# A change to a kernel

A Trainium2 kernel in Tile for eight cores. Each change is traced through the code before it is run; then its result is given, and at the end why.

## The inputs

From the reference program:

~~~python
kernel_name = 'mk_decoder_postln_d1_seqx_r4_506d6e'
~~~

The reference program's inputs, by name, type and shape, before any split over the cores:

~~~text
x: bfloat16 [32, 128, 256]
ctx_1024: bfloat16 [32, 128, 256]
L0_attn_W_xproj: bfloat16 [96, 256]
L0_attn_W_dt: bfloat16 [256, 64]
L0_attn_b_dt: bfloat16 [256]
L0_attn_A_log: bfloat16 [256, 16]
L0_xattn_Wq: bfloat16 [256, 256]
L0_xattn_Wk: bfloat16 [256, 256]
L0_xattn_Wv: bfloat16 [256, 256]
L0_xattn_Wo: bfloat16 [256, 256]
L0_xattn_ln_gamma: bfloat16 [256]
L0_xattn_ln_beta: bfloat16 [256]
L0_ffn_Wg: bfloat16 [256, 8]
L0_ffn_W1: bfloat16 [8, 256, 1024]
L0_ffn_b1: bfloat16 [8, 1024]
L0_ffn_W2: bfloat16 [8, 1024, 256]
L0_ffn_b2: bfloat16 [8, 256]
~~~

## The kernel

This version passes the check below.

~~~python
import contextlib
import itertools
import concourse.bass as bass
import concourse.tile as tile
from concourse import mybir
BF = mybir.dt.bfloat16
F32 = mybir.dt.float32
ALU = mybir.AluOpType
ACT = mybir.ActivationFunctionType
AX = mybir.AxisListType
ALL = ("core_a", "core_b", "hbm")
GROUPS = [list(range(8))]
P = 128
NB = 4
D = 256
NS = 16
NH = 16
NE = 8
FF = 1024
KTOP = 1024
EPS = 1e-5
def input_shard_spec():
    return {
        "x": (ALL, None, None),
        "ctx_1024": (ALL, None, None),
    }
def kernel(tc: tile.TileContext, ins: dict, outs: list) -> None:
    nc = tc.nc
    with contextlib.ExitStack() as st:
        build(tc, nc, ins, outs[0], st)
def build(tc, nc, ins, out, st):
    ET = mybir.EngineType
    pid = nc.sync.partition_id()
    pid_v = nc.vector.partition_id()
    cp = st.enter_context(tc.sbuf_pool(name="const", bufs=1))
    wp = st.enter_context(tc.sbuf_pool(name="work", bufs=2))
    sp = st.enter_context(tc.sbuf_pool(name="small", bufs=4))
    dp = st.enter_context(tc.tile_pool(name="dram", bufs=1, space=bass.MemoryType.DRAM))
    ps = st.enter_context(tc.psum_pool(name="ps", bufs=2))
    man = contextlib.ExitStack()
    man.enter_context(tc.manual_schedule(engines={ET.PE, ET.Activation, ET.DVE, ET.Pool, ET.SP}))
    def psum_dbx():
        return ps.tile([P, 512], F32, name="dbx", tag="dbx", bufs=3)
    def psum_y():
        return ps.tile([P, 256], F32, name="yacc", tag="yacc", bufs=1)
    def psum_big():
        return ps.tile([P, 512], F32, name="big", tag="big", bufs=3)
    def psum_sm(shape, dt=F32):
        return ps.tile(shape, dt, name="sm", tag="sm", bufs=1)
    ones = cp.tile([P, P], BF, name="ones")
    nc.vector.memset(ones[:], 1.0)
    ident = cp.tile([P, P], BF, name="ident")
    nc.gpsimd.affine_select(
        out=ident[:], in_=ones[:], compare_op=ALU.is_equal, fill=0.0, base=0, pattern=[[-1, P]], channel_multiplier=1
    )
    def transpose(dst, src, n):
        nc.tensor.transpose(dst, src, ident[0:n, 0:n])
    warm = ps.tile([P, P], F32, name="warm", tag="yacc", bufs=1)
    for _ in range(28):
        nc.tensor.matmul(warm[:], ones[:], ones[:], start=True, stop=True)
    x_g = [cp.tile([P, 2, D], BF, name=f"x_sb{g}") for g in range(2)]
    x_sb = [x_g[b // 2][:, b % 2] for b in range(NB)]
    xr = ins["x"][:].rearrange("b t d -> t b d")
    wx_n = cp.tile([96, D], BF, name="wx_n")
    nc.scalar.dma_start(out=wx_n[:], in_=ins["L0_attn_W_xproj"][:])
    nc.sync.dma_start(out=x_g[0][:], in_=xr[:, 0:2])
    wdt_n = cp.tile([P, 2, 64], BF, name="wdt_n")
    nc.scalar.dma_start(out=wdt_n[:], in_=ins["L0_attn_W_dt"][:].rearrange("(k p) r -> p k r", p=P))
    alog = cp.tile([P, 2, NS], BF, name="alog")
    nc.sync.dma_start(out=alog[:], in_=ins["L0_attn_A_log"][:].rearrange("(k p) n -> p k n", p=P))
    vec_n = cp.tile([6, P], BF, name="vec_n")
    nc.scalar.dma_start(out=vec_n[0:2, :], in_=ins["L0_attn_b_dt"][:].rearrange("(k p) -> k p", p=P))
    nc.scalar.dma_start(out=vec_n[2:4, :], in_=ins["L0_xattn_ln_gamma"][:].rearrange("(k p) -> k p", p=P))
    nc.scalar.dma_start(out=vec_n[4:6, :], in_=ins["L0_xattn_ln_beta"][:].rearrange("(k p) -> k p", p=P))
    nc.sync.dma_start(out=x_g[1][:], in_=xr[:, 2:4])
    c_sb = cp.tile([P, NB, D], BF, name="c_sb")
    nc.sync.dma_start(out=c_sb[:], in_=ins["ctx_1024"][:].rearrange("b t d -> t b d"))
    w_n = {}
    for nm in ("Wk", "Wv", "Wq", "Wo"):
        w_n[nm] = cp.tile([P, 2, D], BF, name="n_" + nm)
    def load_w(nm):
        nc.sync.dma_start(out=w_n[nm][:], in_=ins["L0_xattn_" + nm][:].rearrange("(k p) d -> p k d", p=P))
    negA = cp.tile([P, 2, NS], F32, name="negA")
    nc.scalar.activation(negA[:], alog[:], ACT.Exp)
    wxT = cp.tile([P, 2, 96], BF, name="wxT")
    t = psum_sm([P, 2, 96], BF)
    for k in range(2):
        transpose(t[:, k], wx_n[:, k * P : (k + 1) * P], 96)
    nc.vector.tensor_copy(wxT[:], t[:])
    xT = cp.tile([P, 2, NB, P], BF, name="xT")
    for g in range(2):
        t = psum_big()[:].bitcast(BF).rearrange("p (k b l) -> p k b l", k=4, b=2)[:, 0:2]
        for bb in range(2):
            for k in range(2):
                transpose(t[:, k, bb], x_sb[2 * g + bb][:, k * P : (k + 1) * P], P)
        nc.vector.tensor_copy(xT[:, :, 2 * g : 2 * g + 2], t)
    wdtT = cp.tile([64, 2, P], BF, name="wdtT")
    t = psum_sm([64, 2, P], BF)
    for k in range(2):
        transpose(t[:, k], wdt_n[:, k, :], P)
    nc.vector.tensor_copy(wdtT[:], t[:])
    vT_ps = psum_sm([P, 6], BF)
    transpose(vT_ps[:], vec_n[:], 6)
    vT = cp.tile([P, 6], F32, name="vT")
    nc.vector.tensor_copy(vT[:], vT_ps[:])
    xTf = xT[:].rearrange("p k b l -> p k (b l)")
    dtl = cp.tile([64, NB * P], BF, name="dtl")
    pl = psum_big()
    for k in range(2):
        nc.tensor.matmul(pl[0:64, :], wxT[:, k, 0:64], xTf[:, k, :], start=(k == 0), stop=(k == 1))
    nc.vector.tensor_copy(dtl[:], pl[0:64, :])
    pz = [psum_dbx(), psum_dbx()]
    delta_t = [cp.tile([P, NB, P], BF, name=f"delta{dt}") for dt in range(2)]
    delta = [[delta_t[dt][:, 2 * g : 2 * g + 2] for dt in range(2)] for g in range(2)]
    for dt in range(2):
        nc.tensor.matmul(pz[dt][:], wdtT[:, dt, :], dtl[:], start=True, stop=True)
        nc.scalar.activation(
            delta_t[dt][:].rearrange("p b l -> p (b l)"), pz[dt][:], ACT.Softplus, bias=vT[:, dt : dt + 1]
        )
    nc.scalar.preload_act_table_set("natural_log_exp_and_others")
    def act_e(*args, **kw):
        return nc.scalar.activation(*args, **kw).ins
    pb = psum_sm([P, NB, NS])
    for b in range(NB):
        for k in range(2):
            nc.tensor.matmul(pb[:, b, :], xT[:, k, b], wxT[:, k, 64:80], start=(k == 0), stop=(k == 1))
    b_tok = cp.tile([P, NB, NS], BF, name="b_tok")
    nc.vector.tensor_copy(b_tok[:], pb[:])
    pc = psum_big()
    for k in range(2):
        nc.tensor.matmul(pc[0:16, :], wxT[:, k, 80:96], xTf[:, k, :], start=(k == 0), stop=(k == 1))
    cT = cp.tile([16, NB, P], BF, name="cT")
    nc.vector.tensor_copy(cT[:].rearrange("n b l -> n (b l)"), pc[0:16, :])
    u = [cp.tile([P, D], BF, name=f"u{b}") for b in range(NB)]
    c_dram = dp.tile([NB, NS, P], BF, name="c_dram")
    bdiag = [[None] * 4 for _ in range(NB)]
    def make_u(b):
        t = psum_sm([P, D], BF)
        for dt in range(2):
            transpose(t[:, dt * P : (dt + 1) * P], delta[b // 2][dt][:, b % 2, :], P)
        nc.vector.tensor_tensor(u[b][:], t[:], x_sb[b], ALU.mult)
    def make_bdiag(b, c, eng):
        bd = wp.tile([P, 4, P], BF, name="bdiag", tag="bdiag", bufs=8)
        bsrc = b_tok[:, b, c * 4 : c * 4 + 4].unsqueeze(2).to_broadcast([P, 4, P])
        if eng is nc.gpsimd:
            nc.gpsimd.affine_select(
                out=bd[:], in_=bsrc, compare_op=ALU.is_equal, fill=0.0, base=0, pattern=[[0, 4], [-1, P]], channel_multiplier=1
            )
        else:
            eng.tensor_tensor(bd[:], ident[:].unsqueeze(1).to_broadcast([P, 4, P]), bsrc, ALU.mult)
        bdiag[b][c] = bd
    a_t = {}
    def make_a_tile(g, dt, c):
        a = cp.tile([P, 2, 4, P], BF, name="a", tag=f"a{dt}{c}")
        nc.gpsimd.memset(a[:, :, :, 0:1], 0.0)
        a_t[g, dt, c] = a
    def exp_a(g, dt, n):
        act_e(
            a_t[g, dt, n // 4][:, :, n % 4, 1:P],
            delta[g][dt][:, :, 1:P],
            ACT.Exp,
            scale=negA[:, dt, n : n + 1],
        )
    for dt in range(2):
        for c in range(4):
            make_a_tile(0, dt, c)
    nc.vector.tensor_scalar(negA[:], negA[:], -1.0, None, ALU.mult)
    make_u(0)
    make_bdiag(0, 0, nc.vector)
    for c in range(1, 4):
        make_bdiag(0, c, nc.gpsimd)
    for n in range(4):
        exp_a(0, 0, n)
    for b in range(1, NB):
        make_u(b)
    c_bc = []
    def load_cbc(b):
        cb = cp.tile([P, NS * P], BF, name="c_bc", tag="cbc", bufs=2)
        nc.sync.dma_start(
            out=cb[:], in_=c_dram[b].rearrange("n l -> (n l)").unsqueeze(0).to_broadcast([P, NS * P])
        )
        c_bc.append(cb)
    nc.sync.dma_start(out=c_dram[:].rearrange("b n l -> n b l"), in_=cT[:])
    load_w("Wk")
    load_cbc(0)
    load_w("Wv")
    load_w("Wq")
    load_cbc(1)
    load_w("Wo")
    wg = cp.tile([P, 2, NE], BF, name="wg")
    nc.sync.dma_start(out=wg[:], in_=ins["L0_ffn_Wg"][:].rearrange("(k p) e -> p k e", p=P))
    wgc = cp.tile([P, 2, 1], BF, name="wgc")
    nc.sync.dma_start(
        out=wgc[:], in_=ins["L0_ffn_Wg"][:].rearrange("(k p) e -> p k e", p=P)[:, :, bass.ds(pid, 1)]
    )
    b1_n = cp.tile([64, P], BF, name="b1_n")
    nc.sync.dma_start(out=b1_n[:], in_=ins["L0_ffn_b1"][:].rearrange("e (f p) -> (e f) p", p=P))
    b2_sb = cp.tile([NE, D], BF, name="b2_sb")
    nc.sync.dma_start(out=b2_sb[:], in_=ins["L0_ffn_b2"][:])
    w1 = []
    w2 = []
    for e in range(NE):
        t1 = cp.tile([P, 2, FF], BF, name=f"w1_{e}")
        nc.sync.dma_start(out=t1[:], in_=ins["L0_ffn_W1"][e].rearrange("(k p) f -> p k f", p=P))
        t2 = cp.tile([P, 8, D], BF, name=f"w2_{e}")
        nc.sync.dma_start(out=t2[:], in_=ins["L0_ffn_W2"][e].rearrange("(k p) d -> p k d", p=P))
        w1.append(t1)
        w2.append(t2)
        if e == 3:
            load_cbc(2)
    load_cbc(3)
    hm = cp.tile([P, 8], BF, name="hm")
    nc.gpsimd.affine_select(
        out=hm[:], in_=ones[:, 0:8], compare_op=ALU.is_ge, fill=0.0, base=0, pattern=[[-16, 8]], channel_multiplier=1
    )
    nc.gpsimd.affine_select(
        out=hm[:], in_=hm[:], compare_op=ALU.is_ge, fill=0.0, base=15, pattern=[[16, 8]], channel_multiplier=-1
    )
    qsc = cp.tile([P, 4], F32, name="qsc")
    nc.gpsimd.tensor_scalar(qsc[:], vT[:, 2:6], 0.25, None, ALU.mult)
    iota_p = cp.tile([P, 1], F32, name="iota_p")
    nc.gpsimd.iota(iota_p[:], pattern=[[0, 1]], base=0, channel_multiplier=1, allow_small_or_imprecise_dtypes=True)
    nhalf = cp.tile([P, 1], F32, name="nhalf")
    nc.gpsimd.memset(nhalf[:], -0.5)
    eps_t = cp.tile([P, 1], F32, name="eps_t")
    nc.gpsimd.memset(eps_t[:], EPS)
    last_exp = [None]
    def ln_stats(src, late=False):
        stt = sp.tile([P, 6], F32, name="bnst")
        nc.vector.bn_stats(stt[:], src)
        mv = sp.tile([P, 2], F32, name="bnmv")
        nc.vector.bn_aggr(mv[:], stt[:])
        rs = sp.tile([P, 2], F32, name="rstd")
        if late:
            nc.gpsimd.tensor_scalar(rs[:, 1:2], mv[:, 1:2], EPS, None, ALU.add)
            nc.gpsimd.tensor_tensor(rs[:, 0:1], rs[:, 1:2], nhalf[:], ALU.pow)
        else:
            act_e(rs[:, 1:2], mv[:, 1:2], ACT.Ln, bias=eps_t[:])
            last_exp[0] = act_e(rs[:, 0:1], rs[:, 1:2], ACT.Exp, scale=-0.5)
        return mv, rs
    def ln_nmr(mr):
        mv, rs = mr
        nm = sp.tile([P, 2], F32, name="nm")
        nc.scalar.activation(nm[:, 1:2], mv[:, 0:1], ACT.Copy, scale=-1.0)
        nc.scalar.activation(nm[:, 0:1], nm[:, 1:2], ACT.Copy, scale=rs[:, 0:1])
        return nm
    def ln_apply_act(dst, src, mr, nm):
        nc.scalar.activation(dst, src, ACT.Identity, scale=mr[1][:, 0:1], bias=nm[:, 0:1])
    def ln_apply(dst, src, mr):
        mv, rs = mr
        nc.vector.tensor_scalar(dst, src, mv[:, 0:1], rs[:, 0:1], ALU.subtract, ALU.mult)
    wT = {}
    def make_wT(nm):
        wT[nm] = cp.tile([P, 2, D], BF, name="T_" + nm)
        t = psum_big()[:].bitcast(BF).rearrange("p (k d) -> p k d", k=4)[:, 0:2]
        for ki in range(2):
            for ko in range(2):
                transpose(t[:, ki, ko * P : (ko + 1) * P], w_n[nm][:, ko, ki * P : (ki + 1) * P], P)
        nc.vector.tensor_copy(wT[nm][:], t)
    kmask = {}
    v_aug = {}
    def kv(b):
        t = psum_sm([P, 2, P], BF)
        for k in range(2):
            transpose(t[:, k], c_sb[:, b, k * P : (k + 1) * P], P)
        cTb = wp.tile([P, 2, P], BF, name="cTb")
        nc.scalar.copy(cTb[:], t[:])
        yield
        pk = psum_big()
        for k in range(2):
            nc.tensor.matmul(pk[:, 0:D], cTb[:, k], wT["Wk"][:, k], start=(k == 0), stop=(k == 1))
        for k in range(2):
            nc.tensor.matmul(pk[:, D : 2 * D], cTb[:, k], wT["Wv"][:, k], start=(k == 0), stop=(k == 1))
        yield
        mr = ln_stats(pk[:, 0:D])
        va = cp.tile([P, NH, 17], BF, name=f"vaug{b}")
        nc.gpsimd.memset(va[:, :, 16:17], 1.0)
        nc.vector.tensor_copy(va[:, :, 0:16], pk[:, D : 2 * D].rearrange("p (h d) -> p h d", h=NH))
        v_aug[b] = va
        yield
        kn = wp.tile([P, D], BF, name="kn")
        ln_apply(kn[:], pk[:, 0:D], mr)
        t = psum_sm([P, 2, P], BF)
        for k in range(2):
            transpose(t[:, k], kn[:, k * P : (k + 1) * P], P)
        kT = wp.tile([P, 2, P], BF, name="kT", bufs=2)
        if b < 2:
            yield
        for k in range(2):
            if b < 2:
                nc.vector.tensor_scalar(
                    kT[:, k], t[:, k], vT[:, 2 + k : 3 + k], vT[:, 4 + k : 5 + k], ALU.mult, ALU.add
                )
            else:
                nc.scalar.activation(
                    kT[:, k], t[:, k], ACT.Identity, scale=vT[:, 2 + k : 3 + k], bias=vT[:, 4 + k : 5 + k]
                )
        if b >= 2:
            yield
        km = cp.tile([P, 2, 8, P], BF, name="kmask", bufs=2)
        kmask[b] = km
        def mask_part(k, q):
            nc.gpsimd.tensor_tensor(
                km[:, k, q * 4 : q * 4 + 4],
                kT[:, k].unsqueeze(1).to_broadcast([P, 4, P]),
                hm[:, q * 4 : q * 4 + 4].unsqueeze(2).to_broadcast([P, 4, P]),
                ALU.mult,
            )
        mask_part(0, 0)
        mask_part(0, 1)
        yield
        mask_part(1, 0)
        mask_part(1, 1)
        yield
    negm = []
    for i in range(2):
        nm_t = cp.tile([P, P], BF, name=f"negm{i}")
        nc.gpsimd.memset(nm_t[:], 0.0)
        negm.append(nm_t)
    x2m12 = cp.tile([P, 2, D], BF, name="x2m12")
    x2m0 = cp.tile([P, D], BF, name="x2m0")
    x2m3 = cp.tile([P, D], BF, name="x2m3")
    x2m = [x2m0[:], x2m12[:, 0], x2m12[:, 1], x2m3[:]]
    xm = [cp.tile([P, 2, P], BF, name=f"xm{b}") for b in range(NB)]
    x2T = [cp.tile([P, 2, P], BF, name=f"x2T{b}") for b in range(NB)]
    pys = {}
    pd = {}
    def dbx(j):
        b, dt, ng = j // 8, (j % 8) // 4, j % 4
        pd[j] = psum_dbx()
        nc.tensor.matmul(
            pd[j][:],
            u[b][:, dt * P : (dt + 1) * P],
            bdiag[b][ng][:].rearrange("p n l -> p (n l)"),
            start=True,
            stop=True,
        )
    hcs = {}
    def ymm(b, q):
        dt, g2 = q // 2, q % 2
        if q == 0:
            pys[b] = psum_y()
            nc.tensor.matmul(pys[b][:], ident[:], x_sb[b], start=True, stop=True)
        for n in range(8):
            nc.tensor.matmul(
                pys[b][:, dt * P : (dt + 1) * P],
                hcs[b, q][:, n * P : (n + 1) * P],
                ident[:],
                start=False,
                stop=(g2 == 1 and n == 7),
                skip_group_check=True,
            )
    POOL_HC = {(b, q) for b in range(3) for q in (0, 1, 2)} | {(3, 0)}
    def stage1(b):
        for q in range(4):
            dt, g2 = q // 2, q % 2
            h = wp.tile([P, 8 * P], BF, name="h", bufs=2)
            for g in range(2):
                j = b * 8 + q * 2 + g
                nc.vector.tensor_tensor_scan(
                    h[:, g * 512 : (g + 1) * 512],
                    a_t[b // 2, dt, g2 * 2 + g][:, b % 2].rearrange("p n l -> p (n l)"),
                    pd[j][:],
                    0.0,
                    ALU.mult,
                    ALU.add,
                )
                if 0 < j < 30:
                    dbx(j + 2)
                if g == 0:
                    hc = wp.tile([P, 8 * P], BF, name="hc", bufs=3)
                    hcs[b, q] = hc
                    if q >= 2:
                        ymm(b, q - 2)
                sl = slice(g * 512, (g + 1) * 512)
                if (b, q) in POOL_HC:
                    nc.gpsimd.tensor_tensor(
                        hc[:, sl], h[:, sl], c_bc[b][:, g2 * 1024 + g * 512 : g2 * 1024 + (g + 1) * 512], ALU.mult
                    )
                elif g == 1:
                    nc.vector.tensor_tensor(hc[:], h[:], c_bc[b][:, g2 * 1024 : (g2 + 1) * 1024], ALU.mult)
                yield
        ymm(b, 2)
        ymm(b, 3)
        yield
    def attention(b):
        x1 = wp.tile([P, D], BF, name="x1")
        mr = ln_stats(pys[b][:], late=(b == 3))
        nm = ln_nmr(mr) if 3 > b >= 1 else None
        yield
        if 3 > b >= 1:
            ln_apply_act(x1[:], pys[b][:], mr, nm)
        else:
            ln_apply(x1[:], pys[b][:], mr)
        t = psum_sm([P, 2, P], BF)
        for k in range(2):
            transpose(t[:, k], x1[:, k * P : (k + 1) * P], P)
        x1T = wp.tile([P, 2, P], BF, name="x1T")
        nc.scalar.copy(x1T[:], t[:])
        pq = psum_big()[:, 0:D]
        for k in range(2):
            nc.tensor.matmul(pq, x1T[:, k], wT["Wq"][:, k], start=(k == 0), stop=(k == 1))
        yield
        mr = ln_stats(pq, late=(b == 3))
        nm = ln_nmr(mr) if 3 > b >= 1 else None
        yield
        qn = wp.tile([P, D], BF, name="qn")
        if 3 > b >= 1:
            ln_apply_act(qn[:], pq, mr, nm)
        else:
            ln_apply(qn[:], pq, mr)
        t = psum_sm([P, 2, P], BF)
        for k in range(2):
            transpose(t[:, k], qn[:, k * P : (k + 1) * P], P)
        qT = wp.tile([P, 2, P], BF, name="qT")
        for k in range(2):
            nc.scalar.activation(
                qT[:, k], t[:, k], ACT.Identity, scale=qsc[:, k : k + 1], bias=qsc[:, 2 + k : 3 + k]
            )
        mx = sp.tile([P, NH], F32, name="mx")
        def smax(c):
            s_ps = psum_big()
            nc.tensor.matmul(
                s_ps[:],
                qT[:, c // 2],
                kmask[b][:, c // 2, (c % 2) * 4 : (c % 2) * 4 + 4, :].rearrange("p h k -> p (h k)"),
                start=True,
                stop=True,
            )
            return s_ps
        def smax2(c, s_ps):
            nc.vector.tensor_reduce(
                mx[:, c * 4 : (c + 1) * 4], s_ps[:].rearrange("p (h k) -> p h k", h=4), AX.X, ALU.max
            )
        s0 = smax(0)
        s1 = smax(1)
        yield
        smax2(0, s0)
        s2 = smax(2)
        smax2(1, s1)
        s3 = smax(3)
        yield
        smax2(2, s2)
        smax2(3, s3)
        ngm = negm[b % 2]
        nc.vector.tensor_scalar(ngm[:, 0:NH], mx[:], -1.0, None, ALU.mult)
        t = psum_sm([P, P], BF)
        transpose(t[:], ngm[:], P)
        mT = wp.tile([P, P], BF, name="mT")
        nc.scalar.copy(mT[:], t[:])
        ats_ = {}
        def st_exp(c):
            st_ps = psum_big()
            for hh in range(4):
                h = c * 4 + hh
                o = st_ps[:, hh * P : (hh + 1) * P]
                nc.tensor.matmul(o, kmask[b][:, c // 2, h % 8, :], qT[:, c // 2], start=True, stop=False)
                nc.tensor.matmul(o, ident[:, h : h + 1].to_broadcast([P, P]), mT[:], start=False, stop=True)
            at = wp.tile([P, 512], BF, name="at", bufs=2)
            act_e(at[:], st_ps[:], ACT.Exp)
            ats_[c] = at
        yield
        st_exp(0)
        st_exp(1)
        yield
        pctx = psum_big()[:, 0 : NH * 17].rearrange("p (h d) -> p h d", h=NH)
        def ctx(c):
            for hh in range(4):
                h = c * 4 + hh
                nc.tensor.matmul(
                    pctx[:, h, :], ats_[c][:, hh * P : (hh + 1) * P], v_aug[b][:, h, :], start=True, stop=True
                )
        ctx(0)
        st_exp(2)
        ctx(1)
        st_exp(3)
        yield
        ctx(2)
        ctx(3)
        yield
        rc = sp.tile([P, NH, 1], F32, name="rc")
        nc.vector.reciprocal(rc[:], pctx[:, :, 16:17])
        cn = wp.tile([P, NH, 16], BF, name="cn")
        nc.vector.tensor_tensor(cn[:], pctx[:, :, 0:16], rc[:].to_broadcast([P, NH, 16]), ALU.mult)
        t = psum_sm([P, 2, P], BF)
        cnf = cn[:].rearrange("p h d -> p (h d)")
        for k in range(2):
            transpose(t[:, k], cnf[:, k * P : (k + 1) * P], P)
        cnT = wp.tile([P, 2, P], BF, name="cnT")
        nc.scalar.copy(cnT[:], t[:])
        po = psum_big()[:, 0:D]
        nc.tensor.matmul(po, ident[:], x1[:], start=True, stop=False)
        for k in range(2):
            nc.tensor.matmul(po, cnT[:, k], wT["Wo"][:, k], start=False, stop=(k == 1))
        yield
        mr = ln_stats(po, late=(b == 3))
        nm = ln_nmr(mr) if 3 > b >= 1 else None
        yield
        x2 = wp.tile([P, D], BF, name="x2")
        if 3 > b >= 1:
            ln_apply_act(x2[:], po, mr, nm)
        else:
            ln_apply(x2[:], po, mr)
        t = psum_sm([P, 2, P], BF)
        for k in range(2):
            transpose(t[:, k], x2[:, k * P : (k + 1) * P], P)
        nc.scalar.copy(x2T[b][:], t[:])
        gather_x2(b)
        yield
    wgr = cp.tile([P, 2, P], BF, name="wgr")
    rng = cp.tile([P, 1], F32, name="rng")
    def route_setup():
        for k in range(2):
            nc.vector.tensor_copy(wgr[:, k], wgc[:, k].to_broadcast([P, P]))
        pn = psum_sm([P, 1])
        for k in range(2):
            nc.tensor.matmul(pn[:], wgr[:, k], wgc[:, k], start=(k == 0), stop=(k == 1))
        phalf = cp.tile([P, 1], F32, name="phalf")
        nc.gpsimd.memset(phalf[:], 0.5)
        nc.vector.tensor_scalar(rng[:], pn[:], 1e-20, None, ALU.add)
        nc.gpsimd.tensor_tensor(rng[:], rng[:], phalf[:], ALU.pow)
    b1T = cp.tile([P, 64], F32, name="b1T")
    def make_b1T():
        t = psum_sm([P, 64], BF)
        transpose(t[:], b1_n[:], 64)
        nc.vector.tensor_copy(b1T[:], t[:])
    R2 = 32.0 * 1.02
    s_all = [cp.tile([P, 2, 512], F32, name=f"s_all{b}") for b in range(NB)]
    s_loc = [cp.tile([P, NE], F32, name=f"s_loc{b}") for b in range(NB)]
    ev = {}
    def gather_x2(b):
        ev[b] = wp.tile([P, 8, 2 * P], BF, name="ev", tag="ev", bufs=2)
        with tc.collective(replica_groups=GROUPS, shared_outs=[ev[b][:]], sems=1) as cc:
            inc = cc.remote_dma_broadcast_einops(
                ev[b][:],
                x2T[b][:].rearrange("p k t -> p (k t)"),
                remote_sem=cc.sems[0],
                repeat="R p f -> S p R f",
            )
            cc.wait_inc(cc.sems[0], inc, acquire=[ev[b][:]], expected_ns=3500)
    def logits(b, engs):
        for half in range(2):
            pr = psum_big()
            for k in range(2):
                nc.tensor.matmul(
                    pr[:].rearrange("p (r t) -> p r t", r=4),
                    wgr[:, k],
                    ev[b][:, half * 4 : (half + 1) * 4, k * P : (k + 1) * P],
                    start=(k == 0),
                    stop=(k == 1),
                )
            if engs[half] is nc.scalar:
                nc.scalar.copy(s_all[b][:, half], pr[:])
            else:
                nc.vector.tensor_copy(s_all[b][:, half], pr[:])
    def mix(b):
        for k in range(2):
            nc.vector.tensor_copy(
                xm[b][:, k].rearrange("p (r t) -> p r t", r=8), ev[b][:, :, bass.ds(pid_v * 16 + k * P, 16)]
            )
        yield
        t = psum_sm([P, 2, P], BF)
        for k in range(2):
            transpose(t[:, k], xm[b][:, k], P)
        nc.scalar.copy(x2m[b], t[:].rearrange("p k t -> p (k t)"))
        pl = psum_sm([P, NE])
        for k in range(2):
            nc.tensor.matmul(pl[:], xm[b][:, k], wg[:, k], start=(k == 0), stop=(k == 1))
        yield
        nc.vector.tensor_copy(s_loc[b][:], pl[:])
        yield
    o_sb = {}
    def make_o(b):
        o = cp.tile([P, NE, D], BF, name=f"o{b}")
        o_sb[b] = [o[:, e] for e in range(NE)]
    def psum_ffn():
        return psum_dbx()
    def ffn_single(b):
        make_o(b)
        prev = None
        pend = []
        def flush():
            while pend:
                dst, po = pend.pop()
                nc.vector.tensor_copy(dst, po[:, 0:D])
        def l1(e, hf, hid):
            ph = psum_ffn()
            for f4 in range(4):
                f = hf * 4 + f4
                for k in range(2):
                    nc.tensor.matmul(
                        ph[:, f4 * P : (f4 + 1) * P],
                        w1[e][:, k, f * P : (f + 1) * P],
                        xm[b][:, k],
                        start=(k == 0),
                        stop=(k == 1),
                    )
            for f4 in range(4):
                f = hf * 4 + f4
                nc.scalar.activation(
                    hid[:, f], ph[:, f4 * P : (f4 + 1) * P], ACT.Gelu, bias=b1T[:, e * 8 + f : e * 8 + f + 1]
                )
        def l2(e, hid):
            po = psum_ffn()
            for f in range(8):
                nc.tensor.matmul(po[:, 0:D], hid[:, f], w2[e][:, f], start=(f == 0), stop=(f == 7))
            pend.append((o_sb[b][e], po))
        for e in range(NE):
            hid = wp.tile([P, 8, P], BF, name="hid", bufs=2)
            l1(e, 0, hid)
            flush()
            yield
            l1(e, 1, hid)
            if prev is not None:
                l2(*prev)
            prev = (e, hid)
            yield
        flush()
        l2(*prev)
        yield
        flush()
        yield
    thr = cp.tile([P, NE, 1], F32, name="thr")
    tstate = {}
    junk = cp.tile([P, 1024], mybir.dt.uint8, name="junk")
    def thr_begin(r):
        if r == 0:
            lo = cp.tile([P, 1], F32, name="lo0")
            nc.vector.tensor_scalar(lo[:], rng[:], -R2 / 2, None, ALU.mult)
            tstate["lo"] = lo
        step = cp.tile([P, 1], F32, name=f"step{r}")
        nc.vector.tensor_scalar(step[:], rng[:], R2 / (128.0 ** (r + 1)), None, ALU.mult)
        tp = cp.tile([P, 1], F32, name=f"tp{r}")
        nc.vector.scalar_tensor_tensor(tp[:], iota_p[:], step[:, 0:1], tstate["lo"][:], ALU.mult, ALU.add)
        tstate["step"], tstate["tp"] = step, tp
        tstate["cnt"] = cp.tile([P, NB], F32, name=f"cnt{r}")
    def thr_count(b, act=False):
        src = s_all[b][:].rearrange("p h t -> p (h t)")
        dst = tstate["cnt"][:, b : b + 1]
        if act:
            ntp = cp.tile([P, 1], F32, name="ntp", bufs=2)
            nc.vector.tensor_scalar(ntp[:], tstate["tp"][:], -1.0, None, ALU.mult)
            junk2 = cp.tile([P, 1024], BF, name="junk2")
            sg = cp.tile([P, 1], F32, name="sg", bufs=2)
            nc.scalar.activation(junk2[:], src, ACT.Sign, bias=ntp[:], accum_out=sg[:])
            nc.vector.tensor_scalar(dst, sg[:], 0.5, 512.0, ALU.mult, ALU.add)
        else:
            nc.vector.tensor_scalar(junk[:], src, tstate["tp"][:, 0:1], 0.0, ALU.is_ge, ALU.add, accum_out=dst)
    def thr_end(r):
        cs = cp.tile([P, 1], F32, name=f"cs{r}")
        nc.vector.tensor_reduce(cs[:], tstate["cnt"][:], AX.X, ALU.add)
        ind = cp.tile([P, 1], BF, name=f"ind{r}")
        nc.vector.tensor_scalar(ind[:], cs[:], float(KTOP) - 0.5, None, ALU.is_ge)
        pj = psum_sm([P, 1])
        nc.tensor.matmul(pj[:], ones[:], ind[:], start=True, stop=True)
        jm = cp.tile([P, 1], F32, name=f"jm{r}")
        nc.vector.tensor_scalar(jm[:], pj[:], -1.0, 0.0, ALU.add, ALU.max)
        lo2 = cp.tile([P, 1], F32, name=f"lo{r + 1}")
        nc.vector.scalar_tensor_tensor(lo2[:], jm[:], tstate["step"][:, 0:1], tstate["lo"][:], ALU.mult, ALU.add)
        tstate["lo"] = lo2
    gm = cp.tile([P, NB, NE], F32, name="gm")
    gmb = cp.tile([P, NB, NE], BF, name="gmb")
    gt = cp.tile([P, NB, NE], F32, name="gt")
    msk = cp.tile([P, NB, NE], F32, name="msk")
    def thresholds():
        for r in range(1, 3):
            thr_begin(r)
            for b in range(4):
                thr_count(b, act=b >= 2)
            thr_end(r)
        with tc.collective(replica_groups=GROUPS, shared_outs=[thr[:]], sems=1) as cc:
            inc = cc.remote_dma_broadcast_einops(
                thr[:], tstate["lo"][:], remote_sem=cc.sems[0], repeat="R p f -> S p R f"
            )
            cc.wait_inc(cc.sems[0], inc, acquire=[thr[:]], expected_ns=600)
    def gate_vals(b):
        nc.scalar.activation(gt[:, b], s_loc[b][:], ACT.Tanh, scale=0.5)
        nc.vector.tensor_scalar(gt[:, b], gt[:, b], 0.5, 0.5, ALU.mult, ALU.add)
    def gates():
        for b in (1, 2, 3, 0):
            nc.vector.tensor_tensor(msk[:, b], s_loc[b][:], thr[:].rearrange("p e o -> p (e o)"), ALU.is_ge)
        nc.vector.tensor_tensor(gm[:], gt[:], msk[:], ALU.mult)
        nc.vector.tensor_copy(gmb[:], gm[:])
    NSP = 3
    upper = cp.tile([P, P], BF, name="upper")
    nc.gpsimd.affine_select(
        out=upper[:], in_=ones[:], compare_op=ALU.is_ge, fill=0.0, base=0, pattern=[[1, P]], channel_multiplier=-1
    )
    iota_s = cp.tile([P, P], BF, name="iota_s")
    nc.gpsimd.iota(
        iota_s[:], pattern=[[1, P]], base=1, channel_multiplier=0, allow_small_or_imprecise_dtypes=True
    )
    posm = cp.tile([P, NSP, NE], F32, name="posm")
    cnt_i = cp.tile([1, 1], mybir.dt.int32, name="cnt_i")
    def ranks():
        mskb = cp.tile([P, NB, NE], BF, name="mskb")
        nc.vector.tensor_copy(mskb[:], msk[:])
        pr = psum_sm([P, 4, NE])
        nc.tensor.matmul(pr[:, 0:3], upper[:], mskb[:, 1:4], start=True, stop=True)
        nc.tensor.matmul(
            pr[:, 1:3], ones[:], mskb[:, 1:2].to_broadcast([P, 2, NE]), start=False, stop=True, skip_group_check=True
        )
        nc.tensor.matmul(pr[:, 2:3], ones[:], mskb[:, 2:3], start=False, stop=True, skip_group_check=True)
        nc.vector.tensor_tensor(posm[:], pr[:, 0:3], msk[:, 1:4], ALU.mult)
        pc = psum_sm([P, NE])
        for b in range(1, 4):
            nc.tensor.matmul(pc[:], ones[:], mskb[:, b], start=(b == 1), stop=(b == 3))
        cm = cp.tile([P, 1], F32, name="cm")
        nc.vector.tensor_reduce(cm[:], pc[:], AX.X, ALU.max)
        nc.vector.tensor_copy(cnt_i[:], cm[0:1, :])
    accs = []
    def acc_start():
        a12 = psum_dbx()
        a3 = psum_y()
        accs.extend([a12[:, 0:D], a12[:, D : 2 * D], a3[:]])
        nc.tensor.matmul(a12[:], ident[:], x2m12[:].rearrange("p b d -> p (b d)"), start=True, stop=True)
        nc.tensor.matmul(a3[:], ident[:], x2m3[:], start=True, stop=True)
        for i in range(NSP):
            b = i + 1
            t = psum_sm([NE, P], BF)
            transpose(t[:], gmb[:, b], P)
            gmT = wp.tile([NE, P], BF, name="gmT")
            nc.vector.tensor_copy(gmT[:], t[:])
            nc.tensor.matmul(accs[i], gmT[:], b2_sb[:], start=False, stop=True, skip_group_check=True)
    def sparse_pass(r):
        if r == 0:
            pos = posm
        else:
            pos = cp.tile([P, NSP, NE], F32, name=f"posm{r}")
            nc.vector.tensor_scalar(pos[:], posm[:], -128.0 * r, None, ALU.add)
        for e in range(NE):
            pt = wp.tile([P, NSP, P], BF, name="pt", bufs=2)
            for i in range(NSP):
                nc.vector.tensor_scalar(pt[:, i], iota_s[:], pos[:, i, e : e + 1], None, ALU.is_equal)
            pg = psum_dbx()
            for k in range(2):
                for i in range(NSP):
                    nc.tensor.matmul(
                        pg[:, k * P : (k + 1) * P],
                        x2m[i + 1][:, k * P : (k + 1) * P],
                        pt[:, i],
                        start=(i == 0),
                        stop=(i == NSP - 1),
                    )
            for i in range(NSP):
                nc.tensor.matmul(
                    pg[:, 256:257], pt[:, i], gmb[:, i + 1, e : e + 1], start=(i == 0), stop=(i == NSP - 1)
                )
            xe = wp.tile([P, 2, P], BF, name="xe")
            nc.scalar.copy(xe[:].rearrange("p k t -> p (k t)"), pg[:, 0:256])
            gs = sp.tile([P, 1], F32, name="gs")
            nc.vector.tensor_copy(gs[:], pg[:, 256:257])
            tp = psum_sm([P, NSP, P], BF)
            for i in range(NSP):
                transpose(tp[:, i], pt[:, i], P)
            ptT = wp.tile([P, NSP, P], BF, name="ptT")
            nc.vector.tensor_copy(ptT[:], tp[:])
            hid = wp.tile([P, 8, P], BF, name="hid", bufs=2)
            for hf in range(2):
                ph = psum_big()
                for f4 in range(4):
                    f = hf * 4 + f4
                    for k in range(2):
                        nc.tensor.matmul(
                            ph[:, f4 * P : (f4 + 1) * P],
                            w1[e][:, k, f * P : (f + 1) * P],
                            xe[:, k],
                            start=(k == 0),
                            stop=(k == 1),
                        )
                for f4 in range(4):
                    f = hf * 4 + f4
                    nc.scalar.activation(
                        hid[:, f], ph[:, f4 * P : (f4 + 1) * P], ACT.Gelu, bias=b1T[:, e * 8 + f : e * 8 + f + 1]
                    )
            po = psum_big()
            for f in range(8):
                nc.tensor.matmul(po[:, 0:D], hid[:, f], w2[e][:, f], start=(f == 0), stop=(f == 7))
            oe = wp.tile([P, D], BF, name="oe")
            nc.vector.tensor_scalar(oe[:], po[:, 0:D], gs[:], None, ALU.mult)
            for i in range(NSP):
                nc.tensor.matmul(
                    accs[i],
                    ptT[:, i],
                    oe[:],
                    start=False,
                    stop=True,
                    skip_group_check=True,
                )
    def combine(b):
        t = psum_sm([NE, P], BF)
        transpose(t[:], gmb[:, b], P)
        gmT = wp.tile([NE, P], BF, name="gmT")
        nc.vector.tensor_copy(gmT[:], t[:])
        pr = psum_big()[:, 0:D]
        nc.tensor.matmul(pr, ident[:], x2m[b], start=True, stop=False)
        nc.tensor.matmul(pr, gmT[:], b2_sb[:], start=False, stop=False)
        for e in range(NE):
            dg = wp.tile([P, P], BF, name="dg", bufs=3)
            nc.vector.tensor_scalar(dg[:], ident[:], gm[:, b, e : e + 1], None, ALU.mult)
            nc.tensor.matmul(pr, dg[:], o_sb[b][e], start=False, stop=(e == NE - 1))
        finish(b, pr)
    outr = out[:].rearrange("(R b) (r t) d -> b R t r d", b=NB, t=16)
    def finish(b, src):
        mr = ln_stats(src, late=True)
        x3 = wp.tile([P, D], BF, name="x3")
        ln_apply(x3[:], src, mr)
        fin = wp.tile([P, 8, D], BF, name="fin", tag="ev", bufs=2)
        with tc.collective(replica_groups=GROUPS, shared_outs=[fin[:]], sems=1) as cc:
            inc = cc.remote_dma_broadcast_einops(fin[:], x3[:], remote_sem=cc.sems[0], repeat="R p f -> S p R f")
            cc.wait_inc(cc.sems[0], inc, acquire=[fin[:]], expected_ns=3500)
        for R in range(8):
            nc.sync.dma_start(out=outr[b, R], in_=fin[R * 16 : (R + 1) * 16])
    def adv(g, n=1):
        for _ in range(n):
            if next(g, "end") == "end":
                return False
        return True
    def acts(lst):
        for f in lst:
            f()
            yield
    def exp_iter(g):
        for dt in range(2):
            for n in range(NS):
                if g == 0 and dt == 0 and n < 4:
                    continue
                if g == 1 and n % 4 == 0:
                    make_a_tile(1, dt, n // 4)
                exp_a(g, dt, n)
                yield
    ex0 = exp_iter(0)
    ex1 = exp_iter(1)
    kvg = [kv(b) for b in range(NB)]
    mx = [mix(b) for b in range(NB)]
    atg = [attention(b) for b in range(NB)]
    def bd(b, c):
        return lambda: make_bdiag(b, c, nc.gpsimd)
    def kvs(b):
        return lambda: adv(kvg[b])
    def wt(nm):
        return lambda: make_wT(nm)
    def mk_u(b):
        return lambda: make_u(b)
    side = {
        0: {
            0: [wt("Wk"), kvs(0), bd(1, 0)],
            1: [wt("Wv"), kvs(0)],
            2: [kvs(0), kvs(1)],
            3: [kvs(0), kvs(1), bd(1, 1)],
            4: [kvs(0), kvs(1)],
            5: [kvs(0), kvs(1), bd(1, 2)],
            6: [kvs(1), wt("Wq")],
            7: [kvs(1), bd(1, 3), wt("Wo")],
        },
        1: {
            0: [],
            1: [bd(2, 0)],
            2: [bd(2, 1)],
            4: [bd(2, 2)],
            6: [bd(2, 3)],
            7: [kvs(2)],
        },
        2: {
            0: [kvs(2), bd(3, 0)],
            1: [kvs(2), bd(3, 1)],
            2: [kvs(2)],
            3: [kvs(2), bd(3, 2)],
            4: [kvs(2), bd(3, 3)],
            7: [kvs(3)],
        },
        3: {
            0: [kvs(3)],
            1: [kvs(3)],
            2: [kvs(3)],
            3: [kvs(3)],
            4: [kvs(3)],
        },
    }
    adv(ex0, 4)
    for j in range(3):
        dbx(j)
    for b in range(NB):
        s = stage1(b)
        for i in range(8):
            adv(s)
            if b == 3 and i == 7:
                adv(s)
            if b >= 2 and i < 4:
                adv(atg[b - 2])
            for f in side[b].get(i, ()):
                f()
            if b >= 1:
                adv(atg[b - 1])
            if b == 3 and i >= 4:
                adv(atg[2])
            if b == 3 and i == 3:
                route_setup()
            if b == 3 and i == 4:
                make_b1T()
            if b == 3 and i == 5:
                logits(0, (nc.scalar, nc.scalar))
                thr_begin(0)
            if b == 3 and i >= 5:
                adv(mx[0])
            if b == 0:
                adv(ex0, 4)
            elif b == 1 and i > 0:
                adv(ex1, 3)
            elif b == 2:
                adv(ex1, 3)
        if b < 3:
            adv(s)
    ffn0 = ffn_single(0)
    for i in range(12):
        adv(atg[3])
        if i in (2, 3, 4):
            adv(mx[1])
        if i == 1:
            logits(1, (nc.scalar, nc.vector))
        if i == 5:
            thr_count(0)
            thr_count(1)
        if i == 8:
            logits(2, (nc.scalar, nc.vector))
        if i in (9, 10, 11):
            adv(mx[2])
        if i not in (5, 6, 7):
            adv(ffn0, 2)
    thr_count(2)
    while adv(ffn0):
        pass
    man.close()
    st.enter_context(tc.manual_schedule(engines={ET.SP}))
    logits(3, (nc.scalar, nc.vector))
    thr_count(3)
    thr_end(0)
    for _ in mx[3]:
        pass
    for b in range(NB):
        gate_vals(b)
    thresholds()
    gates()
    ranks()
    acc_start()
    sparse_pass(0)
    combine(0)
    cnt_v = nc.values_load(cnt_i[:], min_val=0, max_val=NSP * P)
    with tc.If(cnt_v > P):
        sparse_pass(1)
        sparse_pass(2)
    for i in range(NSP):
        finish(i + 1, accs[i])
~~~

## The check

Each version is built for the chip and then run in the instruction-level simulator with its race detector on. The run must end, and the outputs must be finite and agree with the reference within bounds. A version can fail by a data race, a semaphore race, a deadlock, NaN or inf, wrong values, a read of memory that it has not written, or a refusal by the build. The simulator fills memory that was never written with NaN and refuses most reads of bytes that still belong to an earlier tile. Tile gives a tile its slot at its first write; tiles of one tag take their slots in the order in which the code first writes them, while other ready work may be reordered; a deadlock over slots is found when the kernel is built.

## Change 1, to the kernel above

~~~diff
--- before.py
+++ after.py
@@ -643,9 +643,14 @@
             junk2 = cp.tile([P, 1024], BF, name="junk2")
             sg = cp.tile([P, 1], F32, name="sg", bufs=2)
             nc.scalar.activation(junk2[:], src, ACT.Sign, bias=ntp[:], accum_out=sg[:])
-            nc.vector.tensor_scalar(dst, sg[:], 0.5, 512.0, ALU.mult, ALU.add)
+            late_cnt.append((dst, sg))
         else:
             nc.vector.tensor_scalar(junk[:], src, tstate["tp"][:, 0:1], 0.0, ALU.is_ge, ALU.add, accum_out=dst)
+    late_cnt = []
+    def thr_finish():
+        while late_cnt:
+            dst, sg = late_cnt.pop(0)
+            nc.vector.tensor_scalar(dst, sg[:], 0.5, 512.0, ALU.mult, ALU.add)
     def thr_end(r):
         cs = cp.tile([P, 1], F32, name=f"cs{r}")
         nc.vector.tensor_reduce(cs[:], tstate["cnt"][:], AX.X, ALU.add)
@@ -663,11 +668,6 @@
     gt = cp.tile([P, NB, NE], F32, name="gt")
     msk = cp.tile([P, NB, NE], F32, name="msk")
     def thresholds():
-        for r in range(1, 3):
-            thr_begin(r)
-            for b in range(4):
-                thr_count(b, act=b >= 2)
-            thr_end(r)
         with tc.collective(replica_groups=GROUPS, shared_outs=[thr[:]], sems=1) as cc:
             inc = cc.remote_dma_broadcast_einops(
                 thr[:], tstate["lo"][:], remote_sem=cc.sems[0], repeat="R p f -> S p R f"
@@ -923,23 +923,36 @@
             thr_count(1)
         if i == 8:
             logits(2, (nc.scalar, nc.vector))
-        if i in (9, 10, 11):
+        if i in (10, 11):
             adv(mx[2])
         if i not in (5, 6, 7):
-            adv(ffn0, 2)
+            adv(ffn0)
+    adv(mx[2], 3)
+    for b in range(3):
+        gate_vals(b)
     thr_count(2)
+    adv(ffn0, 3)
+    logits(3, (nc.scalar, nc.vector))
+    thr_count(3)
+    adv(mx[3])
+    thr_end(0)
+    adv(mx[3], 2)
+    for r in (1, 2):
+        thr_begin(r)
+        for b in (2, 3):
+            thr_count(b, act=True)
+        for b in (0, 1):
+            thr_count(b)
+        adv(ffn0, 2)
+        thr_finish()
+        thr_end(r)
+        if r == 1:
+            gate_vals(3)
+    thresholds()
     while adv(ffn0):
         pass
     man.close()
     st.enter_context(tc.manual_schedule(engines={ET.SP}))
-    logits(3, (nc.scalar, nc.vector))
-    thr_count(3)
-    thr_end(0)
-    for _ in mx[3]:
-        pass
-    for b in range(NB):
-        gate_vals(b)
-    thresholds()
     gates()
     ranks()
     acc_start()
~~~

### Trace

1. Hunks in order.
 - `thr_count` with `act=True` no longer converts `sg` into its count column. It appends `(dst, sg)` to `late_cnt`, and the new `thr_finish` does the conversion on the Vector engine. Buffers: `sg` (bufs=2), `ntp` (bufs=2), `junk2`, `cnt{r}`.
 - `thresholds()` loses its search loop for r=1,2 and keeps only the collective into `thr`.
 - In the 12-trip loop, `mx[2]` moves from trips 9, 10, 11 to 10, 11, and `ffn0` advances by one a trip instead of two.
 - After the loop, still under `man`: the rest of `mx[2]`, `gate_vals(0..2)`, `thr_count(2)`, three `ffn0` steps, `logits(3)`, `thr_count(3)`, the first step of `mx[3]`, `thr_end(0)`, the rest of `mx[3]`, both search rounds with two `ffn0` steps each and `gate_vals(3)` after round 1, `thresholds()`, then the `ffn0` tail. PSUM tags: `sm` (1), `big` (3), `dbx` (3).
 - The same work after `man.close()` is removed. `gates()` stays there.

2. Is `late_cnt` bound when it is used? It is assigned in `build` right after `thr_count`, long before the main loop. `thr_count` and `thr_finish` close over it. The first call with `act=True` is in round 1. No name is missing.

3. Are all four columns of `cnt0` written before `thr_end(0)`? `thr_begin(0)` runs at b=3, i=5 and makes `cnt0`. Columns 0 and 1 are written at trip 5, column 2 after the loop and column 3 after `logits(3)`. `thr_end(0)` follows, so its `tensor_reduce` over `tstate["cnt"][:]` reads four written columns. Sources: `s_all[0]` at b=3, i=5, `s_all[1]` at trip 1, `s_all[2]` at trip 8, `s_all[3]` just before its count. Closed.

4. Columns in the later rounds. Round 1: `thr_begin(1)` makes `step1`, `tp1` and `cnt1`, with `tp1` from `lo1`, which `thr_end(0)` made. `thr_count(2, act=True)` and `(3, act=True)` queue (`cnt1` col 2, sg A) and (col 3, sg B). Counts 0 and 1 write columns 0 and 1 directly. `thr_finish()` pops both pairs before `thr_end(1)`. The captured `dst` belongs to `cnt1`, since `tstate["cnt"]` is replaced only by the next `thr_begin`. Round 2 is the same with `cnt2`, and the list is empty between rounds. The arithmetic is still 0.5·sg + 512, so the threshold is the same.

5. Could deferring the `sg` read exhaust its two slots? Two `sg` tiles are written per round, and both are read in `thr_finish` before the next round's first Sign. Round 2's first `sg` waits on a Vector read that is earlier in program order. `ntp` also has two slots, released by the Sign activations. `junk2` has one slot, and only the Scalar engine writes it. No later instruction is needed to free any of them.

6. Do the Scalar and Vector orders of a round close a cycle? Vector: step, tp, ntp, ntp, count 0, count 1, the flush of a pending `po`, then two finishes. Scalar: Sign, Sign, then eight Gelu. Tensor: l1 first half, l1 second half, l2. The finishes wait on the Signs, which wait on `ntp`, which is earlier on Vector. The Gelu wait on l1. No edge points backward. A cross-engine read of `sg` needs a semaphore, and Tile derives one from the tile accesses.

7. `ffn0` steps, with A_e = `l1(e,0)` plus flush and B_e = `l1(e,1)` plus l2 of e-1. The loop advances on trips 0–4 and 8–11, nine steps: A0 to A4. `adv(ffn0, 3)` gives B4, A5, B5. Round 1 gives A6, B6 and round 2 gives A7, B7. The while loop then flushes `po6`, does `l2(7)`, flushes and ends. All eight `o_sb[0]` parts are written before `combine(0)`.

8. Does a pending `po` across the new pauses block `dbx`? After B5 the last tiles are ph(A5), ph(B5), po4, with po4 unread. The next is ph(A6) in ph(A5)'s slot, already freed by its Gelu. The flush of po4 comes next on Vector. ph(B6) takes ph(B5)'s slot, and po5 takes po4's after its flush. Nothing inserted in the pauses uses `dbx`: logits uses `big`, while `thr_end` and mix use `sm`. `hid` has two slots: hid 6 reuses hid 4, whose last reader is l2(4) in B5, already issued. Closed.

9. `sm` has one slot, and mix leaves `pl` unread between its second and third steps. Does a new order put another `sm` tile in that gap? `mx[2]`: trip 10 does the `xm` copies; trip 11 does the transposes and `pl`, after `adv(atg[3])` of that trip. Then comes one `adv(ffn0)` (`dbx` only), and `adv(mx[2], 3)` starts with the `s_loc` copy. `mx[3]`: step one runs before `thr_end(0)`, which uses `sm` for `pj`, but step one has no PSUM tile. Steps two and three run together in `adv(mx[3], 2)`. `pj` itself is consumed by `jm` inside `thr_end`. The gap stays clear; had `thr_end(0)` stood between steps two and three, its `pj` write would have waited on a later Vector copy.

10. Are the gathers ready? `attention(3)` has twelve yields and is advanced twelve times, so `gather_x2(3)` is traced at trip 11, before `logits(3)`. `ev` has two slots: `ev[3]` needs `ev[1]` free, whose readers are at trips 1 and 2. `ev[2]` is read by mix at trip 10, and its slot is wanted next by `fin` in `combine(0)`, much later. `logits(3)` puts Tensor and Vector behind the gather, but the gather's source `x2T[3]` is earlier in program order on every core, so no core waits on something behind its own wait.

11. Gates: `s_loc[0]` is written by b=3, i=7, `s_loc[1]` at trip 4, `s_loc[2]` in `adv(mx[2], 3)` just before `gate_vals(0..2)`, and `s_loc[3]` before the rounds, while `gate_vals(3)` follows round 1. All four rows of `gt` are written before `gates()`. For Tanh among Gelu and Sign, the Trainium skill's ScalarE page says the back end places a load before each activation needing one.

12. The collective on `thr` now lies under `man`. Its source is `lo3`, made by `thr_end(2)` just before. `gather_x2` uses the same collective form under the same schedule, with its wait acquiring the buffer. `thr` has its own slot and one write, and is read only in `gates()`. The `ffn0` tail after it does not feed it. No cross-core cycle appears.

13. New operands: the finish is a `tensor_scalar` from SBUF `sg` to an SBUF column with immediates, as before. No tile is added, so space does not grow.

14. Weighing: the riskiest new access is the deferred read of `sg`, closed by `thr_finish()` before `thr_end(r)`. Next is the single `sm` slot around `mx[2]` and `mx[3]`, closed by `adv(mx[2], 3)` and `adv(mx[3], 2)`. Neither becomes a fault, and the values are unchanged. The forecast is that the version passes.

Verdict before the run: it passes the check (chance of passing: 91 in 100).

### Result

The version passed the check.

## Why change 1 passed

A near version deadlocked:

~~~text
concourse.bass_interp.DeadlockException: Deadlock detected!
Tile sm_1897 (needed by I-1898, InstMatmult from kernel.py::660) is waiting for a slot of tag 'sm' (without tag= or offset=, a tile's tag is its name) of pool 'ps' (bufs=1); all of that tag's slots are held by sm_1834.
If the tiles on a line above must be live at the same time, raise bufs= for their tag or give some of them another tag.
Core 0, ins I-1900, InstTensorScalarPtr from kernel.py::662 deadlocked waiting for instruction I-1898, InstMatmult from kernel.py::660 to complete in instruction I-1900
[cut]
~~~

From that version to this one:

~~~diff
--- before.py
+++ after.py
@@ -937,5 +937,5 @@
     adv(mx[3])
     thr_end(0)
-    adv(mx[3])
+    adv(mx[3], 2)
     for r in (1, 2):
         thr_begin(r)
@@ -948,5 +948,4 @@
         thr_end(r)
         if r == 1:
-            adv(mx[3], 2)
             gate_vals(3)
     thresholds()
~~~

The weak place is tag `sm`, which has one PSUM slot (`bufs=1`). `mix(3)` writes `pl` into it, and only the next step, `nc.vector.tensor_copy(s_loc[b][:], pl[:])`, lets it go. `thr_end` needs the same slot for `pj`. `adv(mx[3], 2)` after `thr_end(0)` traces both steps together, so the copy stands on Vector before `thr_end(1)`.

The near version advanced only once there and put the copy after `thr_end(1)` in round 1. Its message names the `InstMatmult` I-1898 that needs sm_1897 while sm_1834 holds the only slot, and Vector instruction I-1900, an `InstTensorScalarPtr`, waiting for I-1898. The message does not say which call they belong to, but the code does. Change 1's hunk puts `gt` at line 668, and the near version differs only from line 937 on, so lines 660 and 662 are `pj`'s matmul and `jm` in `thr_end`. Numbering tiles and instructions in written order back from I-1898, through round 1's counts and its two `ffn0` steps, reaches `pl` of `mix(3)` at 1834, so the call is `thr_end(1)`. Vector follows the written order under `manual_schedule`, so the copy that would free the slot sat behind `jm`, which waited for the slot.

The deciding rule comes from the code and the message: under a manual schedule that orders the reader's engine, a one-slot tag's last reader must be written before any instruction on that reader's queue that depends on the next tile of the tag.

The deferred `sg` read is safe because `thr_finish()` precedes `thr_end(r)` in each round.

On a chip. No chip run of this version is shown, and a pass in the simulator leaves that open.

The trace in hindsight. The forecast was right. Step 9 decided it: it found the `sm` gap, saw that `adv(mx[3], 2)` closes it, and described the wait on a later Vector copy that stopped the near version, though with `thr_end(0)` as its example where the near version had `thr_end(1)`. The counts recheck: nine `ffn0` steps by trip 11, three more, two per round, and twelve yields in `attention`. Step 14 ranked the `sg` read above the `sm` slot; the near version shows the slot to be the closer risk. The pass settles, for the simulator, the doubts in steps 5, 8 and 10 over slots and gathers. No step named a second fault.

To carry over. When work is interleaved by hand under a manual schedule, check for each one-slot PSUM tag that the last reader of a tile is written before any instruction on that reader's engine that needs the tag's next tile.
